# A change to a kernel

A Trainium2 kernel in Tile for eight cores. Each change is traced through the code before it is run; then its result is given, and at the end why.

## The inputs

From the reference program:

~~~python
kernel_name = 'mk_xattn_seq_d1_seqx_r2_fa052a'
~~~

The reference program's inputs, by name, type and shape, before any split over the cores:

~~~text
x: bfloat16 [16, 512, 640]
ctx_2048: bfloat16 [16, 512, 1024]
L0_xattn_to_q_w: bfloat16 [640, 640]
L0_xattn_to_k_w: bfloat16 [1024, 640]
L0_xattn_to_v_w: bfloat16 [1024, 640]
L0_xattn_to_k_object_w: bfloat16 [1024, 640]
L0_xattn_to_v_object_w: bfloat16 [1024, 640]
L0_xattn_to_k_others_w: bfloat16 [1024, 640]
L0_xattn_to_v_others_w: bfloat16 [1024, 640]
L0_xattn_to_k_ip_w: bfloat16 [1024, 640]
L0_xattn_to_v_ip_w: bfloat16 [1024, 640]
L0_xattn_to_out_w: bfloat16 [640, 640]
L0_xattn_to_out_b: bfloat16 [640]
~~~

## The kernel

This version passes the check below.

~~~python
from contextlib import ExitStack
import concourse.bass as bass
from concourse import mybir
from concourse.libnrt import (
    PhysicalAddress,
    get_dma_mask_from_physical,
    logical_to_physical_core_id,
)
from concourse.masks import make_identity
BF = mybir.dt.bfloat16
F32 = mybir.dt.float32
AF = mybir.ActivationFunctionType
ALU = mybir.AluOpType
AX = mybir.AxisListType
PFX = "L0_xattn_to_"
SCALE = 32.0 ** -0.5
GROUPS = [list(range(8))]
SEGS = [("txt", 0, 77), ("obj", 77, 81), ("oth", 81, 85), ("ip", 85, 512)]
WK = {"txt": PFX + "k_w", "obj": PFX + "k_object_w", "oth": PFX + "k_others_w", "ip": PFX + "k_ip_w"}
WV = {"txt": PFX + "v_w", "obj": PFX + "v_object_w", "oth": PFX + "v_others_w", "ip": PFX + "v_ip_w"}
def input_shard_spec():
    allc = ("core_a", "core_b", "hbm")
    return {"x": (allc, None, None), "ctx_2048": (allc, None, None)}
def send_to_rank0(tc, cc, sem, gather, src, slot_of, store, own=lambda: None):
    for arm in tc.SwitchCoreId([mybir.EngineType.Pool, mybir.EngineType.SP], n=256):
        rank = arm.logical % 8
        first = arm.logical - rank
        node = arm.node_id_4
        me = int(arm) % 128
        zero = logical_to_physical_core_id(first, node, trn_type="TRN2")
        if rank == 0:
            own()
            total = 0
            for r in range(1, 8):
                ps = logical_to_physical_core_id(first + r, node, trn_type="TRN2")
                total += bin(get_dma_mask_from_physical(ps, zero)).count("1")
            cc.wait_inc(sem, total, acquire=[gather])
            store()
        else:
            pa = PhysicalAddress.from_phys(zero, node_id=node)
            cc.remote_dma(
                slot_of(rank), src, remote_sem=sem, pid=pa.pnc, routing_id=pa.rid,
                dma_engine_mask=get_dma_mask_from_physical(me, zero),
            )
def plain_attention(tc, ins, emit_out):
    nc = tc.nc
    x, ctx = ins["x"], ins["ctx_2048"]
    with ExitStack() as st:
        cst = st.enter_context(tc.tile_pool(name="pl_c", bufs=1))
        wp = st.enter_context(tc.tile_pool(name="pl_w", bufs=2))
        io = st.enter_context(tc.tile_pool(name="pl_io", bufs=1))
        wk = st.enter_context(tc.tile_pool(name="pl_t", bufs=2))
        ps = st.enter_context(tc.tile_pool(name="pl_ps", bufs=2, space=bass.MemoryType.PSUM))
        ident = cst.tile([128, 128], BF, name="pl_ident")
        make_identity(nc, ident[:])
        wq = cst.tile([128, 5, 640], BF, name="pl_wq")
        nc.sync.dma_start(out=wq[:], in_=ins[PFX + "q_w"].rearrange("(k p) n -> p k n", p=128))
        wo = cst.tile([128, 5, 640], BF, name="pl_wo")
        nc.sync.dma_start(out=wo[:], in_=ins[PFX + "out_w"].rearrange("(k p) n -> p k n", p=128))
        bias = cst.tile([128, 640], BF, name="pl_bias")
        nc.sync.dma_start(out=bias[:], in_=ins[PFX + "out_b"][:].unsqueeze(0).to_broadcast([128, 640]))
        for b in range(2):
            xs = io.tile([128, 4, 640], BF, name="pl_xs")
            nc.sync.dma_start(out=xs[:], in_=x[b].rearrange("(t p) c -> p t c", p=128))
            cs = io.tile([128, 4, 1024], BF, name="pl_cs")
            nc.sync.dma_start(out=cs[:], in_=ctx[b].rearrange("(t p) c -> p t c", p=128))
            xT = io.tile([128, 5, 512], BF, name="pl_xT")
            cT = io.tile([128, 8, 512], BF, name="pl_cT")
            for dst, srct, n in ((xT, xs, 5), (cT, cs, 8)):
                for k in range(n):
                    for t in range(4):
                        pt = ps.tile([128, 128], BF, name="pl_tp")
                        nc.tensor.transpose(pt[:], srct[:, t, k * 128:(k + 1) * 128], ident[:])
                        nc.vector.tensor_copy(dst[:, k, t * 128:(t + 1) * 128], pt[:])
            QT = io.tile([128, 5, 512], BF, name="pl_QT")
            KT = io.tile([128, 5, 512], BF, name="pl_KT")
            for c in range(5):
                pq = ps.tile([128, 512], F32, name="pl_mm")
                for k in range(5):
                    nc.tensor.matmul(pq[:], wq[:, k, c * 128:(c + 1) * 128], xT[:, k, :], start=(k == 0), stop=(k == 4))
                nc.scalar.copy(QT[:, c, :], pq[:])
            V = io.tile([128, 4, 640], BF, name="pl_V")
            cTm = io.tile([128, 8, 4, 128], BF, name="pl_cTm")
            nc.vector.memset(cTm[:], 0.0)
            for si, (s, lo, hi) in enumerate(SEGS):
                h1 = min(hi, 128)
                nc.vector.tensor_copy(cTm[:, :, si, lo:h1], cT[:, :, lo:h1])
            for s, lo, hi in SEGS:
                w = wp.tile([128, 8, 640], BF, name="pl_wkv")
                nc.sync.dma_start(out=w[:], in_=ins[WK[s]].rearrange("(k p) n -> p k n", p=128))
                for c in range(5):
                    pk = ps.tile([128, 512], F32, name="pl_mm")
                    for k in range(8):
                        nc.tensor.matmul(pk[:, lo:hi], w[:, k, c * 128:(c + 1) * 128], cT[:, k, lo:hi], start=(k == 0), stop=(k == 7))
                    nc.scalar.copy(KT[:, c, lo:hi], pk[:, lo:hi])
            vacc = io.tile([128, 640], F32, name="pl_vacc")
            for si, (s, lo, hi) in enumerate(SEGS):
                w = wp.tile([128, 8, 640], BF, name="pl_wkv")
                nc.sync.dma_start(out=w[:], in_=ins[WV[s]].rearrange("(k p) n -> p k n", p=128))
                for t in range(4 if s == "ip" else 1):
                    for h0 in (0, 320):
                        pv = ps.tile([128, 512], F32, name="pl_mm")
                        for k in range(8):
                            lhs = cTm[:, k, si, :] if t == 0 else cT[:, k, t * 128:(t + 1) * 128]
                            nc.tensor.matmul(pv[:, :320], lhs, w[:, k, h0:h0 + 320], start=(k == 0), stop=(k == 7))
                        if t > 0:
                            nc.vector.tensor_copy(V[:, t, h0:h0 + 320], pv[:, :320])
                        elif si == 0:
                            nc.vector.tensor_copy(vacc[:, h0:h0 + 320], pv[:, :320])
                        elif si < 3:
                            nc.vector.tensor_tensor(vacc[:, h0:h0 + 320], pv[:, :320], vacc[:, h0:h0 + 320], ALU.add)
                        else:
                            nc.vector.tensor_tensor(V[:, 0, h0:h0 + 320], pv[:, :320], vacc[:, h0:h0 + 320], ALU.add)
            for qt in range(4):
                attn = wk.tile([128, 640], BF, name="pl_attn")
                for h in range(20):
                    g, r0 = h // 4, 32 * (h % 4)
                    s_ps = ps.tile([128, 512], F32, name="pl_mm")
                    nc.tensor.matmul(s_ps[:], QT[r0:r0 + 32, g, qt * 128:(qt + 1) * 128], KT[r0:r0 + 32, g, :], start=True, stop=True)
                    m = wk.tile([128, 4], F32, name="pl_m")
                    for si, (s, lo, hi) in enumerate(SEGS):
                        nc.vector.tensor_reduce(m[:, si:si + 1], s_ps[:, lo:hi], AX.X, ALU.max)
                    nm = wk.tile([128, 4], F32, name="pl_nm")
                    nc.vector.tensor_scalar(nm[:], m[:], -SCALE, None, ALU.mult)
                    l = wk.tile([128, 4], F32, name="pl_l")
                    p = wk.tile([128, 512], BF, name="pl_p")
                    for si, (s, lo, hi) in enumerate(SEGS):
                        nc.scalar.activation(p[:, lo:hi], s_ps[:, lo:hi], AF.Exp, bias=nm[:, si:si + 1], scale=SCALE, accum_out=l[:, si:si + 1])
                    rl = wk.tile([128, 4], F32, name="pl_rl")
                    nc.vector.reciprocal(rl[:], l[:])
                    pn = wk.tile([128, 512], BF, name="pl_pn")
                    for si, (s, lo, hi) in enumerate(SEGS):
                        nc.vector.tensor_scalar(pn[:, lo:hi], p[:, lo:hi], rl[:, si:si + 1], None, ALU.mult)
                    pt = ps.tile([128, 4, 128], BF, name="pl_tp")
                    for t in range(4):
                        nc.tensor.transpose(pt[:, t, :], pn[:, t * 128:(t + 1) * 128], ident[:])
                    pT = wk.tile([128, 4, 128], BF, name="pl_pT")
                    nc.vector.tensor_copy(pT[:], pt[:])
                    po = ps.tile([128, 32], F32, name="pl_po")
                    for t in range(4):
                        nc.tensor.matmul(po[:], pT[:, t, :], V[:, t, h * 32:(h + 1) * 32], start=(t == 0), stop=(t == 3))
                    nc.scalar.copy(attn[:, h * 32:(h + 1) * 32], po[:])
                pa = ps.tile([128, 5, 128], BF, name="pl_tp")
                for k in range(5):
                    nc.tensor.transpose(pa[:, k, :], attn[:, k * 128:(k + 1) * 128], ident[:])
                aT = wk.tile([128, 5, 128], BF, name="pl_aT")
                nc.vector.tensor_copy(aT[:], pa[:])
                ob = wk.tile([128, 640], BF, name="pl_ob", bufs=3)
                xb = wk.tile([128, 640], F32, name="pl_xb")
                nc.vector.tensor_tensor(xb[:], xs[:, qt, :], bias[:], ALU.add)
                for h0 in (0, 320):
                    pj = ps.tile([128, 512], F32, name="pl_mm")
                    for k in range(5):
                        nc.tensor.matmul(pj[:, :320], aT[:, k, :], wo[:, k, h0:h0 + 320], start=(k == 0), stop=(k == 4))
                    nc.vector.tensor_tensor(ob[:, h0:h0 + 320], pj[:, :320], xb[:, h0:h0 + 320], ALU.add)
                emit_out(b, qt, ob)
Q_W, OUT_W, OUT_B = PFX + "q_w", PFX + "out_w", PFX + "out_b"
LIMIT = 2.0 ** 40
BIAS = 0.8
BACKLOG = 1.0
ROWS = 91
KSEG = ["txt", "obj", "oth"]
def fast_attention(tc, ins, out):
    nc = tc.nc
    x, ctx = ins["x"], ins["ctx_2048"]
    st = ExitStack()
    cst = st.enter_context(tc.tile_pool(name="c", bufs=1))
    big = st.enter_context(tc.tile_pool(name="big", bufs=6))
    r_p = st.enter_context(tc.tile_pool(name="r", bufs=ROWS))
    early = ExitStack()
    one_ps = ExitStack()
    m_ps = one_ps.enter_context(tc.tile_pool(name="mps", bufs=8, space=bass.MemoryType.PSUM))
    s_ps = m_ps
    e_p = early.enter_context(tc.tile_pool(name="e", bufs=1))
    def row():
        return r_p.tile([128, 512], BF, name="R")
    def big_tile(shape=(128, 8, 640)):
        return big.tile(list(shape), BF, name="big")
    rl_all = cst.tile([128, 8, 20, 4], F32, name="rl_all")
    guard = cst.tile([128, 4], F32, name="guard")
    good = cst.tile([128, 4], BF, name="good")
    mine = cst.tile([16, 1], F32, name="mine")
    every = cst.tile([16, 8, 1], F32, name="every")
    worst = cst.tile([16, 1], F32, name="worst")
    unsafe = cst.tile([16, 1], mybir.dt.int32, name="unsafe")
    gather = nc.dram_tensor("gather", [8, 5, 128, 640], BF)
    by_row = out.rearrange("(r n p) c -> r n p c", r=8, n=8)
    net = ExitStack()
    first_cc = net.enter_context(tc.collective(replica_groups=GROUPS, shared_outs=[gather[:]], sems=5))
    first_cc.wait_entry_barrier(synchronizes=[gather[:]])
    second = {}
    def open_second():
        net.close()
        rx = [big_tile((128, 7, 640)) for _ in range(3)]
        second["rx"] = rx
        second["cc"] = net.enter_context(tc.collective(replica_groups=GROUPS, shared_outs=[r[:] for r in rx] + [every[:]], sems=4, stream="late"))
    def emit_out(b, qt, ob):
        n = b * 4 + qt
        def own():
            nc.sync.dma_start(out=by_row[0, n], in_=ob[:])
        if n < 5:
            send_to_rank0(tc, first_cc, first_cc.sems[n], gather[:, n], ob[:], lambda r: gather[r, n],
                          lambda: nc.sync.dma_start(out=by_row[1:8, n], in_=gather[1:8, n]), own)
        else:
            cc, rx = second["cc"], second["rx"][n - 5]
            if n == 5:
                cc.wait_entry_barrier(synchronizes=[r[:] for r in second["rx"]])
            send_to_rank0(tc, cc, cc.sems[n - 5], rx[:], ob[:], lambda r: rx[:, r - 1, :],
                          lambda: nc.sync.dma_start(out=by_row[1:8, n].rearrange("r p c -> p r c"), in_=rx[:]), own)
    def guard_part(i, lo, hi):
        v = rl_all[:, lo:hi].rearrange("p n h s -> p (n h s)")
        nc.vector.tensor_reduce(guard[:, i:i + 1], v, AX.X, ALU.max)
        nc.vector.tensor_reduce(guard[:, i + 1:i + 2], v, AX.X, ALU.min)
        nc.vector.tensor_scalar(good[:, i:i + 1], guard[:, i:i + 1], LIMIT, None, ALU.is_le)
        nc.vector.tensor_scalar(good[:, i + 1:i + 2], guard[:, i + 1:i + 2], 1.0 / LIMIT, None, ALU.is_ge)
    def guard_end():
        cc = second["cc"]
        ps = m_ps.tile([128, 512], F32, name="mm")
        nc.tensor.matmul(ps[:16, :4], vip[0][:, 0, 0:16, 32], good[:], start=True, stop=True)
        nc.vector.tensor_reduce(mine[:], ps[:16, :4], AX.X, ALU.min)
        inc = cc.remote_dma_broadcast_einops(every[:], mine[:], remote_sem=cc.sems[3], repeat="R p f -> S p R f")
        cc.wait_inc(cc.sems[3], inc, acquire=[every[:]])
        nc.vector.tensor_reduce(worst[:], every[:].rearrange("p r f -> p (r f)"), AX.X, ALU.min)
        nc.vector.tensor_scalar(unsafe[:], worst[:], 128.0, None, ALU.is_lt)
    xn = [cst.tile([128, 4, 640], BF, name=f"xn{b}") for b in range(2)]
    wq = cst.tile([128, 5, 640], BF, name="wq")
    bias = cst.tile([128, 640], BF, name="bias")
    def load_x(eng, b):
        for h in range(2):
            eng.dma_start(out=xn[b][:, 2 * h:2 * h + 2], in_=x[b, 256 * h:256 * h + 256].rearrange("(t p) c -> p t c", p=128))
    def load_ctx(eng, dst, b):
        v = ctx[b].rearrange("(qb qi) (cb r) -> cb qi qb r", qi=32, cb=4)
        for cb in range(4):
            eng.dma_start(out=dst[32 * cb:32 * cb + 32], in_=v[cb])
    def load_w(eng, name, parts=1):
        w = big_tile()
        v = ins[name].rearrange("(cb t ci) n -> cb ci t n", cb=4, t=8)
        n = 8 // parts
        for i in range(parts):
            for cb in range(4):
                eng.dma_start(out=w[32 * cb:32 * cb + 32, i * n:(i + 1) * n], in_=v[cb, :, i * n:(i + 1) * n])
        return w
    load_x(nc.sync, 0)
    for k in range(5):
        nc.sync.dma_start(out=wq[:, k], in_=ins[Q_W][k * 128:(k + 1) * 128])
    cs = [big_tile((128, 16, 256)), None]
    load_ctx(nc.sync, cs[0], 0)
    wkip = load_w(nc.sync, WK["ip"], 2)
    wvip = load_w(nc.sync, WV["ip"])
    cs[1] = big_tile((128, 16, 256))
    load_ctx(nc.sync, cs[1], 1)
    wk = {s: load_w(nc.sync, WK[s]) for s in KSEG}
    wv = {s: load_w(nc.sync, WV[s]) for s in KSEG}
    load_x(nc.sync, 1)
    wo = big_tile((128, 5, 640))
    nc.sync.dma_start(out=wo[:], in_=ins[OUT_W].rearrange("(t p) n -> p t n", p=128))
    nc.sync.dma_start(out=bias[:], in_=ins[OUT_B][:].unsqueeze(0).to_broadcast([128, 640]))
    ident = cst.tile([128, 128], BF, name="ident")
    make_identity(nc, ident[:])
    rem = e_p.tile([128, 8, 86], BF, name="rem")
    txt = e_p.tile([128, 8, 154], BF, name="txt")
    sml = e_p.tile([128, 8, 96], BF, name="sml")
    oo = e_p.tile([128, 8, 16], BF, name="oo")
    vip = [cst.tile([128, 3, 20, 33], BF, name=f"vip{b}") for b in range(2)]
    vmix = [cst.tile([128, 4, 20, 33], BF, name=f"vmix{b}") for b in range(2)]
    srem = e_p.tile([128, 20, 33], BF, name="srem")
    stxt = e_p.tile([128, 20, 33], BF, name="stxt")
    ssml = e_p.tile([128, 20, 33], BF, name="ssml")
    nc.gpsimd.memset(sml[:], 0.0)
    for v in vmix:
        nc.gpsimd.memset(v[:], 0.0)
    for v in vip:
        nc.gpsimd.memset(v[:, :, :, 32:33], 1.0)
    for v in (srem, stxt, ssml):
        nc.gpsimd.memset(v[:, :, 32:33], 1.0)
    cT = [[], []]
    def ctx_transpose(b, ts=range(8)):
        for t in ts:
            c = row()
            nc.vector.transpose(c[:].rearrange("p (a c) -> p a c", c=32), cs[b][:, :, t * 32:(t + 1) * 32])
            cT[b].append(c)
            nc.gpsimd.tensor_copy(txt[:, t, b * 77:(b + 1) * 77], c[:, 0:77])
            nc.gpsimd.tensor_copy(oo[:, t, :].rearrange("p (s b n) -> p s b n", s=2, b=2)[:, :, b, :], c[:, 77:85].rearrange("p (s n) -> p s n", s=2))
            nc.gpsimd.tensor_copy(rem[:, t, b * 43:(b + 1) * 43], c[:, 469:512])
        if b == 1 and ts[-1] == 7:
            nc.gpsimd.tensor_copy(sml[:, :, 0:26], txt[:, :, 128:154])
            nc.gpsimd.tensor_copy(sml[:, :, 32:40], oo[:, :, 0:8])
            nc.gpsimd.tensor_copy(sml[:, :, 64:72], oo[:, :, 8:16])
    xT, QT, KT = {}, {}, {}
    def evac(eng, out, in_):
        (eng.copy if eng is nc.scalar else eng.tensor_copy)(out, in_)
    def x_transpose(b, k, eng):
        ps = m_ps.tile([128, 512], BF, name="mm")
        for t in range(4):
            nc.tensor.transpose(ps[:, t * 128:(t + 1) * 128], xn[b][:, t, k * 128:(k + 1) * 128], ident[:])
        xT[b, k] = row()
        evac(eng, xT[b, k][:], ps[:])
    def q_proj(b, ct, eng):
        ps = m_ps.tile([128, 512], F32, name="mm")
        for k in range(5):
            nc.tensor.matmul(ps[:], wq[:, k, ct * 128:(ct + 1) * 128], xT[b, k][:], start=(k == 0), stop=(k == 4))
        QT[b, ct] = row()
        evac(eng, QT[b, ct][:], ps[:])
    def first_x(eng):
        ps = [m_ps.tile([128, 512], BF, name="mm") for _ in range(5)]
        for h in range(2):
            for k in range(5):
                for t in (2 * h, 2 * h + 1):
                    nc.tensor.transpose(ps[k][:, t * 128:(t + 1) * 128], xn[0][:, t, k * 128:(k + 1) * 128], ident[:])
        for k in range(5):
            xT[0, k] = row()
            evac(eng[k], xT[0, k][:], ps[k][:])
    def first_q(eng):
        ps = [m_ps.tile([128, 512], F32, name="mm") for _ in range(5)]
        for k in range(5):
            for ct in range(5):
                nc.tensor.matmul(ps[ct][:], wq[:, k, ct * 128:(ct + 1) * 128], xT[0, k][:], start=(k == 0), stop=(k == 4))
        for ct in range(5):
            QT[0, ct] = row()
            evac(eng, QT[0, ct][:], ps[ct][:])
    def first_k(half, ct, eng):
        if half == 0:
            kps[ct] = m_ps.tile([128, 512], F32, name="mm")
        for k in range(4 * half, 4 * half + 4):
            nc.tensor.matmul(kps[ct][:, :427], wkip[:, k, ct * 128:(ct + 1) * 128], cT[0][k][:, 85:512], start=(k == 0), stop=(k == 7))
        if half == 1:
            evac(eng, k_tile(0, ct)[:, :427], kps[ct][:, :427])
    kps = {}
    def k_tile(b, ct):
        if (b, ct) not in KT:
            KT[b, ct] = row()
        return KT[b, ct]
    def k_ip(b, ct, eng):
        ps = m_ps.tile([128, 512], F32, name="mm")
        for k in range(8):
            nc.tensor.matmul(ps[:, :427], wkip[:, k, ct * 128:(ct + 1) * 128], cT[b][k][:, 85:512], start=(k == 0), stop=(k == 7))
        evac(eng, k_tile(b, ct)[:, :427], ps[:, :427])
    koo = e_p.tile([128, 2, 5, 2, 4], BF, name="koo")
    def k_txt(ct):
        ps = m_ps.tile([128, 512], F32, name="mm")
        v = ps[:, :154].rearrange("p (b n) -> p b n", b=2)
        for k in range(8):
            nc.tensor.matmul(ps[:, :154], wk["txt"][:, k, ct * 128:(ct + 1) * 128], txt[:, k, :], start=(k == 0), stop=(k == 7))
        for b in range(2):
            nc.vector.tensor_copy(k_tile(b, ct)[:, 427:504], v[:, b, :])
    def k_oo(si):
        s = KSEG[1 + si]
        ps = m_ps.tile([128, 512], F32, name="mm")
        for ct in range(5):
            for k in range(8):
                nc.tensor.matmul(ps[:, ct * 8:ct * 8 + 8], wk[s][:, k, ct * 128:(ct + 1) * 128], oo[:, k, si * 8:si * 8 + 8], start=(k == 0), stop=(k == 7))
        nc.vector.tensor_copy(koo[:, si].rearrange("p c b n -> p (c b n)"), ps[:, :40])
        if si == 1:
            for b in range(2):
                for ct in range(5):
                    nc.gpsimd.tensor_copy(k_tile(b, ct)[:, 504:512].rearrange("p (s n) -> p s n", s=2), koo[:, :, ct, b, :])
    def v_block(lhs, w, m, dst, h0):
        ps = m_ps.tile([128, 512], F32, name="mm")
        for k in range(8):
            nc.tensor.matmul(ps[:m, :320], lhs(k), w[:, k, h0:h0 + 320], start=(k == 0), stop=(k == 7))
        nc.vector.tensor_copy(dst[:m, h0 // 32:h0 // 32 + 10, 0:32], ps[:m, :320].rearrange("p (h d) -> p h d", d=32))
    def v_small(h0):
        ps = m_ps.tile([128, 512], F32, name="mm")
        for k in range(8):
            for j, s in enumerate(KSEG):
                nc.tensor.matmul(ps[32 * j:32 * j + 32, :320], sml[:, k, 32 * j:32 * j + 32], wv[s][:, k, h0:h0 + 320], start=(k == 0), stop=(k == 7), tile_position=(0, 32 * j))
        nc.vector.tensor_copy(ssml[:96, h0 // 32:h0 // 32 + 10, 0:32], ps[:96, :320].rearrange("p (h d) -> p h d", d=32))
    def v_moves():
        for b in range(2):
            nc.sync.dma_start(out=vmix[b][0:43, 0], in_=srem[b * 43:(b + 1) * 43])
        nc.sync.dma_start(out=vmix[0][43:120, 1], in_=stxt[0:77])
        nc.sync.dma_start(out=vmix[1][43:94, 1], in_=stxt[77:128])
        nc.sync.dma_start(out=vmix[1][94:120, 1], in_=ssml[0:26])
        for b in range(2):
            nc.sync.dma_start(out=vmix[b][120:124, 2], in_=ssml[32 + 4 * b:36 + 4 * b])
            nc.sync.dma_start(out=vmix[b][124:128, 3], in_=ssml[64 + 4 * b:68 + 4 * b])
    P = {}
    def burst(b, qq, g, pair, block=None):
        nk, nq = (2, 256) if b == 0 else (4, 128)
        tiles = [s_ps.tile([128, 512], F32, name="mm") for _ in range(4)]
        for i in range(nk):
            kt = nk * pair + i
            for j in range(4):
                r = slice(32 * j, 32 * j + 32)
                nc.tensor.matmul(tiles[j][:, i * nq:(i + 1) * nq], KT[b, g][r, kt * 128:(kt + 1) * 128], QT[b, g][r, qq * nq:(qq + 1) * nq], start=True, stop=True)
        for j in range(4):
            p = row()[:] if block is None else block[0][:, block[1] + j, :]
            nc.scalar.activation(p, tiles[j][:], AF.Exp, scale=SCALE)
            P[b, qq, g, pair, j] = p
    def p_slice(b, g, qt, kt, j):
        if b == 0:
            a = (kt % 2) * 256 + (qt % 2) * 128
            return P[0, qt // 2, g, kt // 2, j][:, a:a + 128]
        return P[1, qt, g, 0, j][:, kt * 128:kt * 128 + 128]
    attn = {}
    def pv(b, g, qt, eng):
        if (b, qt) not in attn:
            attn[b, qt] = o_p.tile([128, 640], BF, name="attn", bufs=4)
        t = t_p.tile([128, 4, 4, 32], BF, name="t")
        n = b * 4 + qt
        parts = []
        for u in range(2):
            ps = m_ps.tile([128, 512], F32, name="mm")
            o = ps[:, :264].rearrange("p (h s d) -> p h s d", h=2, s=4)
            for i in range(2):
                j = 2 * u + i
                h = 4 * g + j
                nc.tensor.matmul(o[:, i], p_slice(b, g, qt, 3, j), vmix[b][:, :, h, :], start=True, stop=False)
                for kt in range(3):
                    nc.tensor.matmul(o[:, i, 0, :], p_slice(b, g, qt, kt, j), vip[b][:, kt, h, :], start=False, stop=(kt == 2))
            rl = rl_all[:, n, 4 * g + 2 * u:4 * g + 2 * u + 2, :]
            nc.vector.reciprocal(rl, o[:, :, :, 32])
            parts.append((o, rl))
        for u, (o, rl) in enumerate(parts):
            nc.vector.tensor_tensor(t[:, 2 * u:2 * u + 2], o[:, :, :, 0:32], rl.unsqueeze(3).to_broadcast([128, 2, 4, 32]), ALU.mult)
        t2 = t_p.tile([128, 4, 2, 32], BF, name="t2")
        eng.tensor_tensor(t2[:], t[:, :, 0:2, :], t[:, :, 2:4, :], ALU.add)
        eng.tensor_tensor(attn[b, qt][:, g * 128:(g + 1) * 128].rearrange("p (h d) -> p h d", d=32), t2[:, :, 0, :], t2[:, :, 1, :], ALU.add)
    aT = {}
    def out_t(b, qt, ks, eng):
        pt = m_ps.tile([128, 5, 128], BF, name="mm")
        if (b, qt) not in aT:
            aT[b, qt] = o_p.tile([128, 5, 128], BF, name="aT")
        for i, k in enumerate(ks):
            nc.tensor.transpose(pt[:, i, :], attn[b, qt][:, k * 128:(k + 1) * 128], ident[:])
        evac(eng, aT[b, qt][:, ks[0]:ks[-1] + 1, :], pt[:, :len(ks), :])
    ob, ops = {}, {}
    def add_bias(b):
        for qt in range(4):
            nc.gpsimd.tensor_tensor(xn[b][:, qt, :], xn[b][:, qt, :], bias[:], ALU.add)
    def out_m(b, qt, ks, hs=(0, 320)):
        for h0 in hs:
            if ks[0] == 0:
                ops[b, qt, h0] = m_ps.tile([128, 512], F32, name="mm")
            ps = ops[b, qt, h0]
            for k in ks:
                nc.tensor.matmul(ps[:, :320], aT[b, qt][:, k, :], wo[:, k, h0:h0 + 320], start=(k == 0), stop=(k == 4))
            if ks[-1] == 4:
                if h0 == 0:
                    ob[b, qt] = o_p.tile([128, 640], BF, name="ob", bufs=3)
                nc.vector.tensor_tensor(ob[b, qt][:, h0:h0 + 320], ps[:, :320], xn[b][:, qt, h0:h0 + 320], ALU.add)
    A0 = [(0, 0, g, 0) for g in range(5)]
    A1 = [(0, 1, g, 0) for g in range(5)]
    later = [(0, qh, g, 1) for qh in range(2) for g in range(5)]
    later += [(1, qt, g, 0) for qt in range(4) for g in range(5)]
    def vb(b, t, h0):
        v_block(lambda k: cT[b][k][:, 85 + t * 128:213 + t * 128], wvip, 128, vip[b][:, t], h0)
    halves = (0, 320)
    with tc.manual_schedule(engines={mybir.EngineType.PE, mybir.EngineType.DVE, mybir.EngineType.Pool}):
        first_x([nc.vector if k % 2 == 0 else nc.scalar for k in range(5)])
        ctx_transpose(0)
        first_q(nc.scalar)
        for ct in range(5):
            first_k(0, ct, None)
        for ct in range(5):
            first_k(1, ct, nc.vector)
            if ct in (2, 4):
                burst(*A0[ct // 2 - 1])
        vl = [(0, t, h0) for t in range(3) for h0 in halves]
        mids = A0[2:] + A1[:2]
        for i in range(5):
            vb(*vl[i])
            if i < 4:
                ctx_transpose(1, range(2 * i, 2 * i + 2))
            burst(*mids[i])
        vb(*vl[5])
        k_txt(0)
        burst(*A1[2])
        for ct in range(1, 4):
            k_txt(ct)
        burst(*A1[3])
        k_txt(4)
        k_ip(1, 0, nc.vector)
        burst(*A1[4])
        k_ip(1, 1, nc.vector)
        k_oo(0)
        for ct in range(2, 4):
            k_ip(1, ct, nc.vector)
        k_oo(1)
        k_ip(1, 4, nc.vector)
        burst(*later[0])
        for h0 in halves:
            v_block(lambda k: rem[:, k, :], wvip, 86, srem, h0)
        one_ps.close()
        m_ps = st.enter_context(tc.tile_pool(name="ops", bufs=4, space=bass.MemoryType.PSUM))
        s_ps = st.enter_context(tc.tile_pool(name="sps", bufs=4, space=bass.MemoryType.PSUM))
        burst(*later[1])
        for h0 in halves:
            v_block(lambda k: txt[:, k, 0:128], wv["txt"], 128, stxt, h0)
        burst(*later[2])
        for h0 in halves:
            v_small(h0)
        v_moves()
        burst(*later[3])
        vb(1, 0, 0)
        burst(*later[4])
        later = later[5:]
        early.close()
        t_p = st.enter_context(tc.tile_pool(name="t", bufs=4))
        o_p = st.enter_context(tc.tile_pool(name="o", bufs=2))
        v1 = [(t, h0) for t in range(3) for h0 in halves][1:]
        ready = {}
        clk = {"PE": 0.0, "ACT": 2.1, "DVE": 0.0, "Pool": 5.4}
        add_bias(0)
        banks = [0.0] * 4
        sbank = [2.2] * 4
        live = 15 + 8 + 60
        work = []
        class Task:
            def __init__(self, key, pe, deps, evac, fn, *a, eng="DVE", rows=0, due=99, bank=1, pool=0.0):
                self.key, self.pe, self.deps, self.evac, self.fn, self.a = key, pe, deps, evac, fn, a
                self.eng, self.rows, self.due, self.bank, self.pool = eng, rows, due, bank, pool
            def start(self):
                t = clk["PE"]
                for d in self.deps:
                    if d not in ready:
                        return None
                    t = max(t, ready[d])
                if self.bank:
                    t = max(t, sorted(banks)[self.bank - 1])
                return t
            def run(self):
                t = self.start()
                adds = None
                if self.pool:
                    d = max(clk["DVE"], t + self.pe + 0.2) + self.evac
                    adds = nc.vector if max(clk["Pool"], d) + 1.05 > d + 0.35 + BIAS else nc.gpsimd
                self.fn(*self.a, *([adds] if self.pool else []))
                clk["PE"] = t + self.pe
                end = clk["PE"] + 0.2
                if self.evac:
                    clk[self.eng] = max(clk[self.eng], end) + self.evac
                    end = clk[self.eng] + 0.08
                for _ in range(self.bank):
                    banks.remove(min(banks))
                banks.extend([end - 0.35, end][2 - self.bank:])
                if self.pool and adds is nc.vector:
                    clk["DVE"] += 0.35
                    end = clk["DVE"] + 0.1
                elif self.pool:
                    clk["Pool"] = max(clk["Pool"], end) + self.pool
                    end = clk["Pool"] + 0.1
                ready[self.key] = end
        first = {(1, g): later.index((1, 0, g, 0)) for g in range(5)}
        def proj(i):
            if i >= 10:
                i -= 10
                t, h0 = v1[i]
                return Task(("v1", i), 1.32, [], .42, vb, 1, t, h0, rows=-8 if i == 4 else 0)
            if i < 5:
                k = i
                return Task(("xT", k), .3, [], .6, x_transpose, 1, k, nc.vector, rows=1, due=first[1, 0] - 3)
            ct = i - 5
            return Task(("Q", ct), 1.33, [("xT", k) for k in range(5)], .5, q_proj, 1, ct, nc.vector, rows=-4 if ct == 4 else 1, due=first[1, ct] - 2)
        npj = 0
        order = [(b, g, qt) for b in range(2) for qt in range(4) for g in range(5)]
        for b, g, qt in order:
            end = (b, g, qt) == (1, 4, 3)
            p_dep = [("P", b, qt // 2 if b == 0 else qt, g)] + [("v1", i) for i in range(5 * b)]
            if end:
                work.append(Task(("T", b, qt, 0), .25, [("attn", b, qt, gg) for gg in range(4)], .45, out_t, b, qt, range(4), nc.scalar, eng="ACT"))
                work.append(Task(("M", b, qt, 0), 1.3, [("T", b, qt, 0)], 0, out_m, b, qt, range(4), bank=2))
            work.append(Task(("attn", b, qt, g), .58, p_dep, .93, pv, b, g, qt, pool=1.05, bank=2))
            if npj < 15:
                work.append(proj(npj))
                npj += 1
            if end:
                work.append(Task(("T", b, qt), .1, [("attn", b, qt, g)], .2, out_t, b, qt, [4], nc.vector))
                work.append(Task(("M", b, qt), .35, [("T", b, qt), ("M", b, qt, 0)], .8, out_m, b, qt, [4], bank=0))
            elif g == 4:
                work.append(Task(("T", b, qt), .35, [("attn", b, qt, gg) for gg in range(5)], .58, out_t, b, qt, range(5), nc.scalar, eng="ACT"))
                for h0 in halves:
                    work.append(Task(("M", b, qt) if h0 else ("M", b, qt, h0), .78, [("T", b, qt)], .41, out_m, b, qt, range(5), (h0,)))
        for g in range(5):
            ready["P", 0, 0, g] = 1.8
        total, done = sum(w.pe for w in work) - 5, 0.0
        n = 0
        sends, opening = [], []
        blocks = []
        where = {}
        n_blocks = 2
        def release(w):
            nonlocal live
            nonlocal pvs
            if w.key[0] != "attn":
                return
            pvs += 1
            _, b, qt, g = w.key
            keys = [(1, qt, g, 0)] if b == 1 else [(0, qt // 2, g, p) for p in range(2)]
            for k in keys:
                pv_left[k] = pv_left.get(k, 1 if b == 1 else 2) - 1
                if pv_left[k] == 0:
                    if where.get(k) is None:
                        live -= 4
                    else:
                        where[k][2] -= 1
                        if where[k][1:] == [2, 0]:
                            blocks.remove(where[k])
        pv_left = {}
        pvs = 0
        def room():
            if live + 4 <= ROWS:
                return True
            return len(blocks) < n_blocks or any(x[1] < 2 for x in blocks)
        def place(k):
            nonlocal live
            if live + 4 <= ROWS:
                live += 4
                return None
            x = next((x for x in blocks if x[1] < 2), None)
            if x is None:
                x = [big_tile((128, 10, 512)), 0, 0]
                blocks.append(x)
            x[1] += 1
            x[2] += 1
            where[k] = x
            return (x[0], 4 * (x[1] - 1))
        def run_task(w):
            nonlocal live, done
            work.remove(w)
            w.run()
            live += w.rows
            done += w.pe
            release(w)
            if w.key[0] == "M" and len(w.key) == 3:
                sends.append((ready[w.key], w.key[1], w.key[2]))
            if w.key == ("xT", 4):
                add_bias(1)
                clk["Pool"] = max(clk["Pool"], ready[w.key]) + 5.4
            if w.key == ("attn", 1, 3, 0):
                guard_part(0, 0, 7)
            if opening and w.key[0] == "attn":
                opening[0] -= 1
                if opening[0] == 0:
                    opening.clear()
                    open_second()
        while work or n < len(later):
            while sends and sends[0][0] <= max(clk["PE"], clk["Pool"]) + 0.2:
                _, b, qt = sends.pop(0)
                emit_out(b, qt, ob[b, qt])
                if (b, qt) == (1, 0):
                    opening.append(3)
                clk["Pool"] += 0.3
            t = clk["PE"]
            print("DBG", n, round(t,1), "ACT", round(clk["ACT"],1), "DVE", round(clk["DVE"],1), "Pool", round(clk["Pool"],1), "b", [round(x-t,1) for x in sorted(banks)], [round(x-t,1) for x in sorted(sbank)], "live", live, "pvs", pvs, "room", room())
            best, when = None, 1e9
            if n < len(later) and room() and (later[n][0] == 0 or ("Q", later[n][2]) in ready):
                best, when = "burst", max(t, max(sbank), ready.get(("Q", later[n][2]), 0) if later[n][0] else 0)
                if when <= t + 0.3:
                    when = -1
            if when > 0:
                busy = clk["DVE"] > t + BACKLOG
                def rank(w):
                    if w.due <= n:
                        return 0
                    if w.key[0] == "T":
                        return 1
                    if w.key[0] == "attn":
                        return 4 if busy else 2
                    return 2.5 if w.key[0] == "M" else 3
                for w in sorted(work[:30], key=rank):
                    s = w.start()
                    if s is not None and w.eng == "ACT":
                        s = max(s, clk["ACT"] - 0.6)
                    if s is not None and s < when - 0.1 and live + w.rows <= ROWS:
                        best, when = w, s
                        if s <= t + 0.05:
                            break
            if best == "burst":
                b, qq, g, pair = later[n]
                burst(*later[n], place(later[n]))
                t = max(t, when) + 0.6
                clk["PE"] = t
                for i in range(4):
                    clk["ACT"] = max(clk["ACT"], t + 0.1) + 0.48
                    sbank[i] = clk["ACT"] + 0.15
                live -= 2 * ((b == 0 and qq == 1 and pair == 1) or (b == 1 and qq == 3))
                if pair == 1 or b == 1:
                    ready["P", b, qq, g] = clk["ACT"] + 0.15
                n += 1
                print("DBG burst", round(t-.6,2))
            else:
                assert best is not None
                print("DBG  ", best.key, round(when,2))
                run_task(best)
        for _, b, qt in sends:
            emit_out(b, qt, ob[b, qt])
        guard_part(2, 7, 8)
        guard_end()
    net.close()
    return unsafe, st
def exact_attention(tc, ins, out):
    nc = tc.nc
    gather = nc.dram_tensor("gather_exact", [8, 8, 128, 640], BF)
    by_row = out.rearrange("(r n p) c -> r n p c", r=8, n=8)
    with tc.collective(replica_groups=GROUPS, shared_outs=[gather[:]], sems=8) as cc:
        cc.wait_entry_barrier(synchronizes=[gather[:]])
        def emit_out(b, qt, ob):
            n = b * 4 + qt
            send_to_rank0(tc, cc, cc.sems[n], gather[:, n], ob[:], lambda r: gather[r, n],
                          lambda: nc.sync.dma_start(out=by_row[1:8, n], in_=gather[1:8, n]),
                          lambda: nc.sync.dma_start(out=by_row[0, n], in_=ob[:]))
        plain_attention(tc, ins, emit_out)
def kernel(tc, ins, outs):
    nc = tc.nc
    out = outs[0].rearrange("b s c -> (b s) c")
    unsafe, st = fast_attention(tc, ins, out)
    flag = nc.values_load(unsafe[0:1, 0:1], min_val=0, max_val=1)
    st.close()
    with tc.If(flag != 0):
        exact_attention(tc, ins, out)
~~~

## The check

Each version is built for the chip and then run in the instruction-level simulator with its race detector on. The run must end, and the outputs must be finite and agree with the reference within bounds. A version can fail by a data race, a semaphore race, a deadlock, NaN or inf, wrong values, a read of memory that it has not written, or a refusal by the build. The simulator fills memory that was never written with NaN and refuses most reads of bytes that still belong to an earlier tile. Tile gives a tile its slot at its first write; tiles of one tag take their slots in the order in which the code first writes them, while other ready work may be reordered; a deadlock over slots is found when the kernel is built.

## Change 1, to the kernel above

~~~diff
--- before.py
+++ after.py
@@ -156,6 +156,7 @@
                 emit_out(b, qt, ob)
 Q_W, OUT_W, OUT_B = PFX + "q_w", PFX + "out_w", PFX + "out_b"
 LIMIT = 2.0 ** 40
+LAST = (1, 3, 4)
 BIAS = 0.8
 BACKLOG = 1.0
 ROWS = 91
@@ -412,11 +413,31 @@
             nc.vector.reciprocal(rl, o[:, :, :, 32])
             parts.append((o, rl))
         for u, (o, rl) in enumerate(parts):
-            nc.vector.tensor_tensor(t[:, 2 * u:2 * u + 2], o[:, :, :, 0:32], rl.unsqueeze(3).to_broadcast([128, 2, 4, 32]), ALU.mult)
-        t2 = t_p.tile([128, 4, 2, 32], BF, name="t2")
-        eng.tensor_tensor(t2[:], t[:, :, 0:2, :], t[:, :, 2:4, :], ALU.add)
-        eng.tensor_tensor(attn[b, qt][:, g * 128:(g + 1) * 128].rearrange("p (h d) -> p h d", d=32), t2[:, :, 0, :], t2[:, :, 1, :], ALU.add)
-    aT = {}
+            nc.vector.tensor_tensor(t[:, :, 2 * u:2 * u + 2, :].rearrange("p s h d -> p h s d"), o[:, :, :, 0:32], rl.unsqueeze(3).to_broadcast([128, 2, 4, 32]), ALU.mult)
+        if (b, qt, g) == LAST:
+            raw.append(t)
+            return
+        t2 = t_p.tile([128, 2, 4, 32], BF, name="t2")
+        eng.tensor_tensor(t2[:], t[:, 0:2], t[:, 2:4], ALU.add)
+        eng.tensor_tensor(attn[b, qt][:, g * 128:(g + 1) * 128].rearrange("p (h d) -> p h d", d=32), t2[:, 0], t2[:, 1], ALU.add)
+    aT, raw = {}, []
+    def last_t():
+        ps = m_ps.tile([128, 512], F32, name="mm")
+        for i in range(4):
+            nc.tensor.matmul(ps[:, :128], raw[0][:, i].rearrange("p h d -> p (h d)"), ident[:], start=(i == 0), stop=(i == 3))
+        nc.vector.tensor_copy(aT[1, 3][:, 4, :], ps[:, :128])
+    def last_m(half):
+        if half == 0:
+            ob[1, 3] = o_p.tile([128, 640], BF, name="ob", bufs=3)
+        for h0 in (0, 320):
+            cols = slice(h0, h0 + 320)
+            if half == 0:
+                ops[h0] = m_ps.tile([128, 512], F32, name="mm")
+                nc.tensor.matmul(ops[h0][:, :320], ident[:], xn[1][:, 3, cols], start=True, stop=False)
+            for k in range(4) if half == 0 else [4]:
+                nc.tensor.matmul(ops[h0][:, :320], aT[1, 3][:, k, :], wo[:, k, cols], start=False, stop=(k == 4))
+            if half == 1:
+                evac(nc.scalar if h0 else nc.vector, ob[1, 3][:, cols], ops[h0][:, :320])
     def out_t(b, qt, ks, eng):
         pt = m_ps.tile([128, 5, 128], BF, name="mm")
         if (b, qt) not in aT:
@@ -428,17 +449,13 @@
     def add_bias(b):
         for qt in range(4):
             nc.gpsimd.tensor_tensor(xn[b][:, qt, :], xn[b][:, qt, :], bias[:], ALU.add)
-    def out_m(b, qt, ks, hs=(0, 320)):
-        for h0 in hs:
-            if ks[0] == 0:
-                ops[b, qt, h0] = m_ps.tile([128, 512], F32, name="mm")
-            ps = ops[b, qt, h0]
-            for k in ks:
-                nc.tensor.matmul(ps[:, :320], aT[b, qt][:, k, :], wo[:, k, h0:h0 + 320], start=(k == 0), stop=(k == 4))
-            if ks[-1] == 4:
-                if h0 == 0:
-                    ob[b, qt] = o_p.tile([128, 640], BF, name="ob", bufs=3)
-                nc.vector.tensor_tensor(ob[b, qt][:, h0:h0 + 320], ps[:, :320], xn[b][:, qt, h0:h0 + 320], ALU.add)
+    def out_m(b, qt, h0):
+        ps = m_ps.tile([128, 512], F32, name="mm")
+        for k in range(5):
+            nc.tensor.matmul(ps[:, :320], aT[b, qt][:, k, :], wo[:, k, h0:h0 + 320], start=(k == 0), stop=(k == 4))
+        if h0 == 0:
+            ob[b, qt] = o_p.tile([128, 640], BF, name="ob", bufs=3)
+        nc.vector.tensor_tensor(ob[b, qt][:, h0:h0 + 320], ps[:, :320], xn[b][:, qt, h0:h0 + 320], ALU.add)
     A0 = [(0, 0, g, 0) for g in range(5)]
     A1 = [(0, 1, g, 0) for g in range(5)]
     later = [(0, qh, g, 1) for qh in range(2) for g in range(5)]
@@ -476,14 +493,14 @@
         k_oo(0)
         for ct in range(2, 4):
             k_ip(1, ct, nc.vector)
+        one_ps.close()
+        m_ps = st.enter_context(tc.tile_pool(name="ops", bufs=4, space=bass.MemoryType.PSUM))
+        s_ps = st.enter_context(tc.tile_pool(name="sps", bufs=4, space=bass.MemoryType.PSUM))
         k_oo(1)
         k_ip(1, 4, nc.vector)
         burst(*later[0])
         for h0 in halves:
             v_block(lambda k: rem[:, k, :], wvip, 86, srem, h0)
-        one_ps.close()
-        m_ps = st.enter_context(tc.tile_pool(name="ops", bufs=4, space=bass.MemoryType.PSUM))
-        s_ps = st.enter_context(tc.tile_pool(name="sps", bufs=4, space=bass.MemoryType.PSUM))
         burst(*later[1])
         for h0 in halves:
             v_block(lambda k: txt[:, k, 0:128], wv["txt"], 128, stxt, h0)
@@ -524,7 +541,8 @@
                 adds = None
                 if self.pool:
                     d = max(clk["DVE"], t + self.pe + 0.2) + self.evac
-                    adds = nc.vector if max(clk["Pool"], d) + 1.05 > d + 0.35 + BIAS else nc.gpsimd
+                    late = self.key[1:] in ((1, 3, 3), LAST)
+                    adds = nc.vector if late or max(clk["Pool"], d) + 1.05 > d + 0.35 + BIAS else nc.gpsimd
                 self.fn(*self.a, *([adds] if self.pool else []))
                 clk["PE"] = t + self.pe
                 end = clk["PE"] + 0.2
@@ -559,18 +577,18 @@
             p_dep = [("P", b, qt // 2 if b == 0 else qt, g)] + [("v1", i) for i in range(5 * b)]
             if end:
                 work.append(Task(("T", b, qt, 0), .25, [("attn", b, qt, gg) for gg in range(4)], .45, out_t, b, qt, range(4), nc.scalar, eng="ACT"))
-                work.append(Task(("M", b, qt, 0), 1.3, [("T", b, qt, 0)], 0, out_m, b, qt, range(4), bank=2))
+                work.append(Task(("M", b, qt, 0), 1.3, [("T", b, qt, 0)], 0, last_m, 0, bank=2))
             work.append(Task(("attn", b, qt, g), .58, p_dep, .93, pv, b, g, qt, pool=1.05, bank=2))
             if npj < 15:
                 work.append(proj(npj))
                 npj += 1
             if end:
-                work.append(Task(("T", b, qt), .1, [("attn", b, qt, g)], .2, out_t, b, qt, [4], nc.vector))
-                work.append(Task(("M", b, qt), .35, [("T", b, qt), ("M", b, qt, 0)], .8, out_m, b, qt, [4], bank=0))
+                work.append(Task(("T", b, qt), .1, [("attn", b, qt, g)], .2, last_t))
+                work.append(Task(("M", b, qt), .35, [("T", b, qt), ("M", b, qt, 0)], .8, last_m, 1, bank=0))
             elif g == 4:
                 work.append(Task(("T", b, qt), .35, [("attn", b, qt, gg) for gg in range(5)], .58, out_t, b, qt, range(5), nc.scalar, eng="ACT"))
                 for h0 in halves:
-                    work.append(Task(("M", b, qt) if h0 else ("M", b, qt, h0), .78, [("T", b, qt)], .41, out_m, b, qt, range(5), (h0,)))
+                    work.append(Task(("M", b, qt) if h0 else ("M", b, qt, h0), .78, [("T", b, qt)], .41, out_m, b, qt, h0))
         for g in range(5):
             ready["P", 0, 0, g] = 1.8
         total, done = sum(w.pe for w in work) - 5, 0.0
~~~

### Trace

1. The diff, hunk by hunk.
 - `LAST = (1, 3, 4)` is a new module constant.
 - `pv`: tile `t` ([128,4,4,32], tag "t", 4 slots) changes from (head, segment, d) to (segment, head, d). `t2` becomes [128,2,4,32]. For LAST, `t` is appended to `raw` and both adds are skipped.
 - New `last_t` (one "mm" bank, four matmuls against `ident`, a copy to `aT[1, 3][:, 4, :]`) and `last_m` (two "mm" banks, the residual through an identity matmul, two evacuations into `ob[1, 3]`).
 - `out_m` loses `ks`/`hs` and takes one `h0`.
 - `one_ps.close()` and the pools `ops`/`sps` (4+4 banks) move ahead of `k_oo(1)`.
 - `late` sets `adds` to `nc.vector` for keys (1,3,3) and LAST.
 - The final T and M tasks call `last_t` and `last_m`.

2. Layout in `pv`. The write is `t[:, :, 2 * u:2 * u + 2, :].rearrange("p s h d -> p h s d")`, shape [128,2,4,32], against `o[:, :, :, 0:32]` (head, segment, d) and `rl.unsqueeze(3)` broadcast to [128,2,4,32]. The shapes agree. At u=0 heads 0,1 of all four segments are written, at u=1 heads 2,3, so all 512 elements per partition are filled. The output has steps 32, 128, 1, three free dims that do not merge; the Trainium skill describes the tensor_tensor layout as three 3-D patterns and takes the partition from dim 0 separately, so three element dims fit. There is one PSUM input, and every operand starts at partition 0.

3. The sums. `t[:, 0:2] + t[:, 2:4]` gives seg0+seg2 and seg1+seg3, each [4,32]; `t2[:, 0] + t2[:, 1]` adds all four segments per head. The destination is `attn[...]` viewed as (h, d), [128,4,32]. These are the old values in the same association. On Pool all operands are SBUF, so its PSUM prohibition is not touched.

4. Does LAST match the right call? `pv(b, g, qt, eng)` takes g before qt, but the test builds `(b, qt, g)`, so it fires for b=1, qt=3, g=4. `end` is `(b, g, qt) == (1, 4, 3)`, the same item. The key is `("attn", 1, 3, 4)`, so `self.key[1:]` is (1,3,4), also consistent. `attn[1, 3][:, 512:640]` is now never written. Its readers: `out_t(1, 3, range(4), ...)` reads columns 0..511 only, and the old `[4]` call is gone. No unwritten read arises.

5. `last_t` algebra. Stationary `raw[0][:, i]` is [128 queries, 128 (h d)], contiguous; moving is `ident`. The result is raw.T, that is [channel, query], and start at i=0 with stop at i=3 sums four segments in fp32. It lands in `aT[1, 3][:, 4, :]`, matching what a transpose of attn columns 512..639 would put there. All operands are bf16 and the output is F32 in PSUM, which is legal for TensorE. The bank is one [128,512] F32 tile, 2 KiB.

6. Can `last_t` raise a missing key? It uses `aT[1, 3]` without creating it, whereas `out_t` created it on demand. Its declared dependency is only attn(1,3,4), so the order against ("T",1,3,0) must be worked out.
 - T0 needs attn(1,3,0..3). Bursts go g=0..4, so P for g=4 is ready after g=3, and an equal start keeps list order because the choice demands `s < when - 0.1`. So pv g=3 runs before g=4.
 - With `late`, the scheduler's clock charges adds on DVE for both, though LAST skips them. Let d2 be the DVE end of g=2. A Pool choice for g=2 requires its end by d2+1.15, so ready is at most about d2+1.25. For g=4, d4 is at least d2+0.93+0.35+0.93, then another 0.35 and 0.1, about d2+2.66. T0 is therefore startable before T.
 - T0 is also limited to `clk["ACT"] - 0.6`. P for g=4 is ready only at the last burst's ACT clock plus 0.15, so burst work does not hold T0 past T. An earlier `out_t` adds 0.58 of ACT time, inside the 0.6 allowance.
 - Both have rank 1, and T0 is earlier in `work`. T0 is chosen first, so `aT[1, 3]` exists.

7. Lifetime of `raw[0]`. Tag "t" has four slots and LAST is the last pv, so no later t claims the slot; one that did would in any case wait on the release after the matmuls.

8. `last_m(0)`. For h0=0 and 320: a new bank, `ident.T @ xn[1][:, 3, cols]` with start=True, then k=0..3 with start=False. The later call adds k=4 with stop=True. `aT[1, 3][:, 0:4]` comes from T0, a dependency of M0; index 4 comes from T, a dependency of M. Each open group owns its bank, so no other `first_mm` clears its bits, the hazard the Trainium skill warns of. `xn[1][:, 3]` carries the bias: `add_bias(1)` is emitted at ("xT", 4), far earlier, and the read after that Pool write is tracked. Multiplying bf16 by identity is exact, so the former DVE addend is reproduced. `ob, ops = {}, {}` lies outside the removed lines and still defines `ops`.

9. Bank deadlock? M0 holds two of four "mm" banks until M. The final pv takes two and frees them after its `tensor_tensor` reads; these need only P, V and rl, not M. `last_t` then takes one bank, its copy frees it, and M needs no new bank. The before version also took 2, 2 and 1 from this tag. No cycle among the tiles; slots come from a free pool.

10. `last_m(1)` evacuation: DVE copies columns 0..319 from one bank, ScalarE columns 320..639 from another. The banks differ, so the two engines do not collide, and the halves of `ob[1, 3]` are disjoint. The dictionary entry is made at half 0, before `emit_out(b, qt, ob[b, qt])`. The slot is claimed only at the DVE write; of three "ob" slots, the one of (1,0) was sent earlier as n=4.

11. `out_m` calls: regular tasks pass `b, qt, h0`, matching the new signature. ("M",b,qt,0) precedes ("M",b,qt) by list order with equal dependency and rank, so `ob[b, qt]` exists for h0=320. No call with `range` is left. `last_t` receives no arguments because `pool` is 0.

12. Pool move. At the new `one_ps.close()` every mps tile already has its readers emitted: kps by `first_k(1, ...)`, k_txt and k_ip by their evacs, `burst(*A1[4])` by its Exp calls. `k_oo(1)` and `k_ip(1, 4)` draw from the 4-bank `ops`, `burst(*later[0])` from `sps`, needing exactly four. The nested functions read `m_ps`/`s_ps` at call time, so the rebinding takes effect. The first new tiles wait on finished readers only; none of those depends on later PE work. Emission order, rows and KT producers are unchanged: `later[0]` still follows the Pool copies of `k_oo(1)` into columns 504:512.

13. Scheduler drift: `late` alters clocks only from attn(1,3,3) on. `guard_part(0, 0, 7)` at attn(1,3,0), the opening of the second collective, and `place` decisions precede that. `rl` for LAST is still written before the early return, so `guard_part(2, 7, 8)` reads complete data. Semaphores of the sends are untouched.

14. Weighing: no fault was found. The riskiest new access is `aT[1, 3]` in `last_t`, with no declared dependency on T0; the timing in step 6 and list order close it. Next is the held pair of banks, closed by the count in step 9. The forecast is a pass.

Verdict before the run: it passes the check (chance of passing: 88 in 100).

### Result

The version passed the check.

## Why change 1 passed

A near version was refused by the build:

~~~text
AssertionError: matmul: the stationary operand (lhsT) lowers to [[512, 128], [128, 4], [1, 32]], which must be a [K, M] pattern with exactly one free dimension (got 3 dims including the partition dim); slice or rearrange lhsT so its free dims merge (the compiler back end: "RHS AP can only have one free dimension")
~~~

From that version to this one:

~~~diff
--- before.py
+++ after.py
@@ -414,16 +414,16 @@
             parts.append((o, rl))
         for u, (o, rl) in enumerate(parts):
-            nc.vector.tensor_tensor(t[:, 2 * u:2 * u + 2], o[:, :, :, 0:32], rl.unsqueeze(3).to_broadcast([128, 2, 4, 32]), ALU.mult)
+            nc.vector.tensor_tensor(t[:, :, 2 * u:2 * u + 2, :].rearrange("p s h d -> p h s d"), o[:, :, :, 0:32], rl.unsqueeze(3).to_broadcast([128, 2, 4, 32]), ALU.mult)
         if (b, qt, g) == LAST:
             raw.append(t)
             return
-        t2 = t_p.tile([128, 4, 2, 32], BF, name="t2")
-        eng.tensor_tensor(t2[:], t[:, :, 0:2, :], t[:, :, 2:4, :], ALU.add)
-        eng.tensor_tensor(attn[b, qt][:, g * 128:(g + 1) * 128].rearrange("p (h d) -> p h d", d=32), t2[:, :, 0, :], t2[:, :, 1, :], ALU.add)
+        t2 = t_p.tile([128, 2, 4, 32], BF, name="t2")
+        eng.tensor_tensor(t2[:], t[:, 0:2], t[:, 2:4], ALU.add)
+        eng.tensor_tensor(attn[b, qt][:, g * 128:(g + 1) * 128].rearrange("p (h d) -> p h d", d=32), t2[:, 0], t2[:, 1], ALU.add)
     aT, raw = {}, []
     def last_t():
         ps = m_ps.tile([128, 512], F32, name="mm")
         for i in range(4):
-            nc.tensor.matmul(ps[:, :128], raw[0][:, :, i, :], ident[:], start=(i == 0), stop=(i == 3))
+            nc.tensor.matmul(ps[:, :128], raw[0][:, i].rearrange("p h d -> p (h d)"), ident[:], start=(i == 0), stop=(i == 3))
         nc.vector.tensor_copy(aT[1, 3][:, 4, :], ps[:, :128])
     def last_m(half):
~~~

The version passes because the new layout of `t` makes each segment's slab contiguous. The rule is in the near version's message: a stationary operand must lower to a [K, M] pattern with exactly one free dimension.

In the near version `t` was [128, head, segment, d], and `last_t` took `raw[0][:, :, i, :]`. Heads there lie 4 x 32 = 128 elements apart, with only 32 read at each, so `[128, 4], [1, 32]` cannot merge and the build refused it. Here `pv` writes `t[:, :, 2 * u:2 * u + 2, :].rearrange("p s h d -> p h s d")`, so for fixed `i` heads lie 32 apart and each holds 32. `raw[0][:, i].rearrange("p h d -> p (h d)")` is one run of 128 elements. The permuted order moved to the VectorE output, where steps 32, 128, 1 are allowed; the two adds were re-indexed to `t[:, 0:2]`, `t[:, 2:4]`, `t2[:, 0]` and `t2[:, 1]`, so every head still sums its four segments.

The other place to break is `aT[1, 3]`: `last_t` indexes it without creating it. `out_t` for `range(4)` must be chosen first; in the scheduler's own clocks attn(1,3,3) is ready before attn(1,3,4) and list order settles a tie, so it is; a missing key would have stopped this build.

The trace in hindsight. The forecast was right. Step 5 decided it: "contiguous" for the 128 stationary elements is what the near version lacked, though the step does not state the one-free-dimension rule, and step 14 ranked the `aT[1, 3]` order as the riskiest instead.

Step 6's sums recount for g=2: at most d2+1.25 against 0.93+0.35+0.93+0.35+0.1 = 2.66. They leave out g=3, which T0 also needs: with d3 its DVE end, it is ready at d3+0.35+0.1 = d3+0.45, while g=4 is ready no earlier than d3+0.35+0.93+0.35+0.1 = d3+1.73, so the order still holds. Its ScalarE allowance of 0.58 against 0.6 is an estimate, as is step 13's claim that all `place` decisions precede attn(1,3,3), which no line fixes.

The pass settles the key lookup, the four "mm" banks under `last_m` and the earlier `one_ps.close()` for the build and the simulator; a chip was not run.

To carry over. When a reduction is folded into matmuls by slicing an existing tile as the stationary operand, check that the slice's free dims merge into one; if not, permute the producer's output and re-index every other reader of that tile.
